# A change to a kernel

A Trainium2 kernel in raw Bass. Each change is traced through the code before it is run; then its result is given, and at the end why.

## The inputs

The reference program's inputs, by name, type and shape:

~~~text
x: float32 [4, 1024, 256]
ctx_1024: float32 [4, 77, 256]
mask_BxSxS2_bk1: bool [4, 1024, 77]
L0_attn_W_kv_down: float32 [256, 128]
L0_attn_W_k_up: float32 [128, 256]
L0_attn_W_v_up: float32 [128, 256]
L0_attn_W_q: float32 [256, 256]
L0_attn_W_q_rope: float32 [256, 32]
L0_attn_W_k_rope: float32 [128, 32]
L0_attn_W_o: float32 [256, 256]
L0_xattn_q_w: float32 [256, 256]
L0_xattn_q_b: float32 [256]
L0_xattn_k_w: float32 [256, 256]
L0_xattn_k_b: float32 [256]
L0_xattn_v_w: float32 [256, 256]
L0_xattn_v_b: float32 [256]
L0_ffn_Wr: float32 [8, 256]
L0_ffn_w1: float32 [8, 256, 512]
L0_ffn_w3: float32 [8, 256, 512]
L0_ffn_w2: float32 [8, 512, 256]
~~~

## The kernel

This version passes the check below. Parts that the changes do not touch are left out, as marked.

~~~python
from contextlib import ExitStack
import numpy as np
import concourse.bass as bass
from concourse import mybir
F32 = mybir.dt.float32
F32R = mybir.dt.float32r
BF16 = mybir.dt.bfloat16
U32 = mybir.dt.uint32
U8 = mybir.dt.uint8
ALU = mybir.AluOpType
ACT = mybir.ActivationFunctionType
AX = mybir.AxisListType
P = 128
B, T, D = 4, 1024, 256
NT = T // P
NH, HD, DR, DC = 16, 16, 32, 128
NS, NSP = 77, 96
E = 8
HG = 4
NG = NH // HG
F = 512
NB = 2 * B * T // P + E
CAP = B * T + P
# ... lines 24 to 29 stand in the diff
MASKED = -1e9 / X_SCALE
CAUSAL = -1e30
WIDE = 256
HALF = T // 2
W_KV, W_Q, W_QR, W_KU, W_VU, W_KR, W_O = 0, 256, 768, 896, 1152, 1408, 1472
W_COLS = 1984
PROJ = ([("x", c, h) for h in range(2) for c in range(2)] + [("qr", 0, h) for h in range(2)]
        + [("ckv", 0, h) for h in range(2)] + [("kr", 0, h) for h in range(2)]
        + [("q", c, h) for c in range(2) for h in range(2)] + [("k", c, h) for c in range(2) for h in range(2)] + [("v", 0, j) for j in range(4)])
N_PROJ = len(PROJ)
N_SPLIT = 14
SPLIT = [sum(name in ("x", "ckv", "q", "k") for name, _, _ in PROJ[:u]) for u in range(N_PROJ)]
ROPE = [u for u in range(N_PROJ) if PROJ[u][0] in ("qr", "kr")]
QK = [u for u in range(N_PROJ) if PROJ[u][0] in ("q", "k")]
VALUES = [u for u in range(N_PROJ) if PROJ[u][0] == "v"]
LAST_PE = ((0, 1), (2, 3), (4,), (5,), (6,), (7,), (8, 9), (10,), (11, 12), (13, 14), (15, 16), (17,))
LAST_ACT = ((0, 1), (2, 3), (), (4,), (6,), (7, 5), (), (10,), (11, 12), (13, 14, 8), (15, 16, 9), (17,))
ROPE_STEPS = ((), ((0, 0),), ((0, 1), (1, 0)), ((1, 1),), ((2, 0),), ((3, 0),), ((2, 1),), ((3, 1),))
S1_UNITS = ([(i, (h, h + 1)) for i in range(NT // 2) for h in range(0, HG, 2)]
            + [(i, (h,)) for i in range(NT // 2, NT) for h in range(HG)])
SECOND = NT // 2 * HG // 2
N_S1 = len(S1_UNITS) + 1
S2_STEPS = [(j, c) for j in range(NT) for c in range(2) if c == 1 or j < NT // 2]
N_S2 = len(S2_STEPS) * HG
N_PV = len(S2_STEPS)
DIAG = [u for u, (j, c) in enumerate(S2_STEPS) if j * P >= c * HALF]
LAG = 1
S1_TIME = [int(t) for t in np.cumsum([0] + [len(hs) * (i + 1) * P + 64 for i, hs in S1_UNITS] + [P])]
S2_TIME = [int(t) for t in np.cumsum([0] + [(c + 1) * HALF - max(j * P, c * HALF) + 64 for j, c in S2_STEPS for _ in range(HG)])]
# ... lines 59 to 65 left out
        self.eng, self.sem, self.base, self.per, self.n = eng, sem, base, per, 0
# ... lines 67 to 70 left out
def layer(nc, x, ctxT, mask, w_all, kwT, qw, vwT, qb, kb, vb, wrT, w1, w3, w2, ident, causal, before,
          numbers, filling, rope, out):
    ctx = ExitStack()
    with ctx:
        top = [16512]
        def at(name, shape, dt, offset=None):
            size = int(np.prod(shape[1:])) * mybir.dt.size(dt)
            if offset is None:
                offset = top[0]
                top[0] += (size + 63) // 64 * 64
            return nc.alloc_sbuf_tensor_at(name, shape, dt, offset=offset)
# ... lines 82 to 84 left out
        def sem(name):
            return ctx.enter_context(nc.semaphore(name))
# ... lines 87 to 92 left out
        one = at("one", [P, P], F32)
        num = at("num", [P, NB], F32)
        kept = top[0]
        cs = at("cs", [2 * DR, T], F32)
        wh = at("wh", [P, W_COLS], F32R)
        wl = at("wl", [P, W_COLS], F32R)
        m_all = at("m_all", [P, 2, B, NSP], F32)
        brow = at("brow", [P, B, NSP], F32)
        vall = at("vall", [NSP, B, D], F32)
        wr = at("wr", [P, 2, NSP], F32)
        vaug = at("vaug", [P, NT, NH, HD + 1], F32)
        nmax = at("nmax", [P, HG * NT], F32)
        nmaxT = at("nmaxT", [HG * NT, P], F32R)
        xa_at = top[0]
        xa = at("xa", [P, NT, D], F32)
        stg = at("stg", [P, 2, 2, HALF], F32R, xa_at)
        ckh = at("ckh", [P, T], F32R)
        ckl = at("ckl", [P, T], F32R)
        r2 = region(16384)
        oT = at("oT", [P, NG, T], F32, r2)
        r1 = region(32768)
# ... lines 114 to 126 stand in the diff
        att = at("att", [P, NT, D], F32, r1 + 8192)
        sc = at("sc", [P, NT, NS], F32, kbs_at)
        keep = at("keep", [P, NT, NS], F32, kbs_at + 2496)
        neg = at("neg", [P, NT, NS], F32, kbs_at + 2 * 2496)
        pxT = at("pxT", [NSP, NT, P], F32, kbs_at + 3 * 2496 + 640)
        after_kbs = top[0]
        px = at("px", [P, NT, NSP], F32)
        x2 = at("x2", [P, NT, W_ROW], F32)
        x2b = at("x2b", [P, NT, W_ROW], F32, r1 - NT * W_ROW * 4 // 64 * 64 - 64)
        ids = at("ids", [P, NT], F32)
        mk = at("mk", [P, NT, NS], U8)
        picks = at("picks", [P, NT, 2], F32)
        bef = at("bef", [P, P], F32)
        oh = at("oh", [P, 3, NT, E], F32)
        run_ = at("run_", [P, NT, E], F32)
        pos = at("pos", [P, NT, E], F32)
        sel = at("sel", [P, 2, NT, E], F32)
        slf = at("slf", [P, 2, NT], F32)
        slots = at("slots", [P, 2, NT], U32)
        exp_at = at("exp_at", [P, E], F32)
# ... lines 147 to 154 left out
        lg = at("lg", [P, 3, NT, E], F32)
        top8 = at("top8", [P, NT, E], F32)
        idx8 = at("idx8", [P, NT, E], U32)
        sl = at("sl", [P, 4, NT], F32)
        set_at = qs_at + 16384
        w_in = at("w_in", [P, W_COLS], F32, r1)
        cst_f = at("cst_f", [P, 2, P], F32, set_at + 13376)
        cxT = at("cxT", [P, 2, B * NS], F32, set_at)
        kw_s = at("kw_s", [P, 2, D], F32, set_at + 2560)
        qw_s = at("qw_s", [P, 2, D], F32, set_at + 4608)
        vw_s = at("vw_s", [P, 2, D], F32, set_at + 6656)
        kxT = at("kxT", [P, 2, B * NS], F32, set_at + 8704)
        bias_s = at("bias_s", [P, 4], F32, set_at + 11264)
        qb_b = at("qb_b", [P, 2, P], F32, set_at + 11328)
        vb_b = at("vb_b", [P, D], F32, set_at + 12352)
        ps = ctx.enter_context(nc.psum_tensor("ps", [P, 8, 512], F32))
        scr_q = nc.dram_tensor("scr_q", [B, 2, D, T], F32)
        scr_k = nc.dram_tensor("scr_k", [B, 2, D, T], F32)
        sums = nc.dram_tensor("sums", [2 * B * T + 2 * E * P, D], F32)
# ... lines 174 to 179 stand in the diff
        with nc.Block() as block:
            @block.sync
            def _(sp):
                sp.dma_start(w_in[:, :], w_all).then_inc(s_w, 16)
                sp.dma_start(idf[:, :], ident).then_inc(s_c, 16)
                sp.dma_start(cst_f[:, :, :], causal).then_inc(s_c, 16)
                sp.dma_start(cs[:, :], rope).then_inc(s_c, 16)
                sp.dma_start(bef[:, :], before).then_inc(s_c, 16)
                sp.dma_start(num[:, :], numbers[:, 0:NB]).then_inc(s_c, 16)
                sp.dma_start(exp_at[:, :], numbers[:, NB:NB + E]).then_inc(s_c, 16)
                sp.dma_start(ids[:, :], numbers[:, NB + E:]).then_inc(s_c, 16)
                sp.wait_ge(s_init, 1)
                sp.dma_start(wr[:, :, 0:E], wrT.rearrange("(c p) e -> p c e", p=P)).then_inc(s_c, 16)
            @block.scalar
            def _(act):
                act.dma_start(cxT[:, :, :], ctxT.rearrange("(c p) n -> p c n", p=P)).then_inc(s_cx, 16)
                act.dma_start(kw_s[:, :, :], kwT.rearrange("(c p) n -> p c n", p=P)).then_inc(s_cx, 16)
                act.dma_start(qw_s[:, :, :], qw.rearrange("(c p) n -> p c n", p=P)).then_inc(s_cx, 16)
                act.dma_start(vw_s[:, :, :], vwT.rearrange("(c p) n -> p c n", p=P)).then_inc(s_cx, 16)
                act.dma_start(bias_s[:, 0:2], qb).then_inc(s_cx, 16)
                act.dma_start(bias_s[:, 2:4], kb).then_inc(s_cx, 16)
                act.dma_start(vb_b[:, :], vb.rearrange("(o n) -> o n", o=1).to_broadcast([P, D])).then_inc(s_cx, 16)
                act.wait_ge(s_w, 16)
                act.activation(wh[:, :], w_in[:, :], ACT.Copy).then_inc(s_wh, 1)
            @block.gpsimd
            def _(pool):
                pool.dma_start(xa[:, :, :], x[0].rearrange("(t p) d -> p t d", p=P)).then_inc(s_x, 16)
                pool.dma_start(xs[E * CAP:ROWS], filling[E * P:]).then_inc(s_sc, 16)
                pool.memset(wr[:, :, :], 0.0).then_inc(s_init, 1)
                pool.memset(m_all[:, :, :, :], 0.0).then_inc(s_init, 1)
                pool.memset(vall[:, :, :], 0.0).then_inc(s_init, 1)
                pool.memset(vaug[:, :, :, HD:HD + 1], 1.0).then_inc(s_init, 1)
                pool.memset(px[:, :, :], 0.0).then_inc(s_init, 1)
# ... lines 213 to 218 stand in the diff
                dve.wait_ge(s_c, 128)
                dve.tensor_copy(cst_b[:, 0, :], idf[:, :]).then_inc(s_wl, 1)
                dve.tensor_copy(cst_b[:, 1:3, :], cst_f[:, :, :]).then_inc(s_wl, 1)
                dve.wait_ge(s_wh, 1)
                dve.tensor_tensor(wl[:, :], w_in[:, :], wh[:, :].bitcast(F32), ALU.subtract).then_inc(s_wl, 1)
        s_pr, s_ph, s_pl = sem("proj_ready"), sem("proj_high"), sem("proj_low")
        s_rr, s_rs, s_vc = sem("rope_psum_read"), sem("rope_done"), sem("v_copied")
        s_stg = [sem(f"stage{i}_saved") for i in range(2)]
        s_qk = [[sem(f"heads_set{p}_half{h}") for h in range(2)] for p in range(2)]
        s_kb = [sem(f"klow_half{h}") for h in range(2)]
        s_s1, s_s1r = sem("scores_for_max"), sem("max_taken")
        s_mx = sem("max_rows_placed")
        s_s2, s_exp, s_pv = sem("scores_ready"), sem("probs_ready"), sem("probs_used")
        s_oT, s_tri, s_seen = sem("heads_out_copied"), sem("later_keys_zeroed"), sem("pool_saw_probs")
        s_xr, s_mk = sem("residual_loaded"), sem("mask_loaded")
        s_t1, s_t1r = sem("attn_turned"), sem("attn_normed")
        s_t2, s_t2h, s_t2l = sem("attnT_ready"), sem("attnT_high"), sem("attnT_low")
        s_t3, s_t3r = sem("y_ready"), sem("y_added")
        s_ve1, s_pow1, s_ln1 = sem("var1_ready"), sem("rstd1_ready"), sem("x1_ready")
# ... lines 238 to 241 left out
        s_t7, s_t7r = sem("xy_ready"), sem("xy_added")
        s_ve2, s_pow2, s_ln2 = sem("var2_ready"), sem("rstd2_ready"), sem("x2_ready")
# ... lines 244 to 250 left out
        s_ones = [sem(f"ones_row_set{p}") for p in range(2)]
# ... lines 252 to 260 left out
        def s2_bank(n):
            return (4, 5, 2, 3)[n % 4] if n >= (NG - 1) * N_S2 or n % N_S2 >= LATE else 4 + n % 2
# ... lines 263 to 265 left out
        assert r1 - kept >= 4 * 2 * E * 2 * F and kas_at == r1 + 32768 and qs_at == r1 + 65536
        w13h = at("w13h", [P, E, 2, 2, F], F32R, kept)
        w13l = at("w13l", [P, E, 2, 2, F], F32R, r1)
        w2s = at("w2s", [P, E, F // P, D], F32, qs_at)
        top[0] = kbs_at
# ... lines 271 to 313 left out
        def over(n, k):
            return n > k if isinstance(n, int) else True
        def last(n):
            return isinstance(n, int) and n == NB - 1
# ... lines 318 to 321 left out
                for k in range(3, 3 + DEEP):
                    steps(DEEP * m + k, k % DEEP, m + k // DEEP)
            steps(NB - 1, DEEP - 1, NB // DEEP - 1)
        def row0(eng, n):
            return eng.value_load(first[0:1, n:n + 1] if isinstance(n, int) else first[0:1, bass.ds(n, 1)],
                                  min_val=0, max_val=ROWS - P)
        with nc.Block() as block:
            @block.gpsimd
            def _(pool):
                def hold(before_):
                    pool.wait_ge(s_held, before_ + 1)
                    pool.tensor_tensor(mark[:, 1:2], nhalf[:, 0:1], nhalf[:, 0:1], ALU.mult).then_inc(s_held, 1)
                pool.tensor_tensor(mark[:, 1:2], nhalf[:, 0:1], nhalf[:, 0:1], ALU.mult).then_inc(s_held, 1)
                def rope_add(b, m):
                    pool.wait_ge(s_rr, b * 4 + m + 1)
                    pool.sem_inc(s_seen, 1)
                    pool.tensor_tensor(rt[:, m % 2, 2, :], rt[:, m % 2, 0, :], rt[:, m % 2, 1, :], ALU.add).then_inc(s_ra, 1)
                def rope_low(b, m):
                    cols = slice(m % 2 * HALF, (m % 2 + 1) * HALF)
                    pool.wait_ge(s_rh, b * 4 + m + 1)
# ... lines 342 to 353 stand in the diff
                    pool.wait_ge(s_exp, (b * NG + g) * N_S2 + (u + 1) * HG)
                    pool.sem_inc(s_seen, 1)
                    pool.affine_select(pT[:, u % 2, :, 0:P], pT[:, u % 2, :, 0:P], pattern=[[0, HG], [1, P]], compare_op=ALU.is_ge,
                                       fill=zero, base=0, channel_multiplier=-1).then_inc(s_tri, 1)
                def batch(b, then):
                    for g in range(NG):
                        for n in range(len(DIAG)):
                            zero_later_keys(b, g, n)
                            if then and g == NG - 1:
                                for m, low_ in ROPE_STEPS[n]:
                                    (rope_low if low_ else rope_add)(b + 1, m)
                        if g == 0:
                            pool.wait_ge(s_sc, b * 2 * NT * 16 + 16)
                            pool.tensor_tensor(mark[:, 0:1], nhalf[:, 0:1], nhalf[:, 0:1], ALU.mult).then_inc(s_left, 1)
                    def power(k, hf, ready, done_sem):
# ... lines 369 to 374 stand in the diff
                        for s in s_stg:
                            pool.wait_ge(s, (b + 1) * 64 + 64)
                        pool.sem_inc(s_seen, 1)
                        pool.dma_start(xa[:, :, :], x[bass.ds((b + 2) % B, 1)].rearrange("o (t p) d -> p (o t) d", p=P)
# ... lines 379 to 384 stand in the diff
                    hold(b)
                    for t in range(NT):
                        for k, rows in enumerate((x2, x2b)):
                            pool.indirect_dma_start(
                                out=xs[:, :], out_offset=bass.IndirectOffsetOnAxis(slots[:, k, t:t + 1], 0),
                                in_=rows[:, t, :], in_offset=None).then_inc(s_sc, 16)
                with pool.Fori(0, B - 1) as b:
                    batch(b, True)
                batch(B - 1, False)
                def send(n, d, uses):
                    pool.wait_ge(s_yc, n + 1)
                    hold(B + n)
                    pool.indirect_dma_start(out=sums[:, :], out_offset=bass.IndirectOffsetOnAxis(ib[:, d, :], 0),
                                            in_=yb[:, d, :], in_offset=None).then_inc(s_ys[d], 16)
                over_blocks(pool, send)
                for q in range(NQ):
                    if q % 2 == 0:
                        pool.wait_ge(s_z[q + 1], 16)
                        pool.wait_ge(s_z2[q + 1], 16)
                        pool.tensor_tensor(z[:, q + 1, :, :], z[:, q + 1, :, :], z2[:, q + 1, :, :], ALU.add).then_inc(s_zo, 1)
# ... lines 405 to 407 left out
            def _(sp):
                def load_heads(b, g, h, scr, dst, parts):
                    p, cols = g % 2, slice(h * HALF, (h + 1) * HALF)
                    for r, part in enumerate(parts):
                        src = scr[bass.ds(b, 1), part, g * HG * HD:(g + 1) * HG * HD, cols]
                        sp.dma_start(dst[r * HD:(r + 1) * HD, p, :, cols].bitcast(F32),
                                     src.rearrange("o (h r) n -> r (o h) n", r=HD)).then_inc(s_qk[p][h], 16)
                def load_q(b, g, h):
                    load_heads(b, g, h, scr_q, qs, (0, 1))
                def load_k(b, g, h):
                    load_heads(b, g, h, scr_k, kas, (0, 0))
                def load_klow(b, g, h):
                    cols = slice(h * HALF, (h + 1) * HALF)
                    for r in range(2):
                        src = scr_k[bass.ds(b, 1), 1, g * HG * HD:(g + 1) * HG * HD, cols]
                        sp.dma_start(kbs[r * HD:(r + 1) * HD, :, cols].bitcast(F32),
                                     src.rearrange("o (h r) n -> r (o h) n", r=HD)).then_inc(s_kb[h], 16)
                def place_rope(dst, part, sem_):
                    for h in range(2):
                        cols = slice(h * HALF, (h + 1) * HALF)
                        for k in range(2):
                            src = rs[:, part + (k if part == 0 else 0), cols].bitcast(F32)
                            sp.dma_start(dst[DR + k * DR:2 * DR + k * DR, :, cols].bitcast(F32),
                                         src.rearrange("p (o n) -> p o n", o=1).to_broadcast([DR, HG, HALF])
                                         ).then_inc(sem_[h], 16)
                def save_part(b, m):
                    name, c, h = PROJ[QK[m]]
                    sp.wait_ge(s_pl, b * N_SPLIT + 7 + m)
                    sp.sem_inc(s_spw, 1)
                    dst = (scr_q if name == "q" else scr_k)[bass.ds(b, 1), :, c * P:(c + 1) * P, h * HALF:(h + 1) * HALF]
# ... lines 438 to 444 stand in the diff
                    place_rope(qs[:, 0], 0, s_qk[0])
                    for m in range(6):
                        save_part(b, m)
                    sp.wait_ge(s_rs, b * 4 + 4)
                    sp.wait_ge(s_pr, b * N_PROJ + QK[3] + 1)
                    place_rope(kas[:, 0], 2, s_qk[0])
                    place_ones(0)
                    for m in range(6, 8):
                        save_part(b, m)
                    for s in s_stg:
                        sp.wait_ge(s, b * 64 + 64)
                    sp.sem_inc(s_spw, 1)
                    for h in range(2):
                        load_q(b, 0, h)
                        load_k(b, 0, h)
                    if first:
                        sp.wait_ge(s_xm, 3)
                        sp.wait_ge(s_xm_read, B + 3)
                    else:
                        sp.wait_ge(s_s2, b * NG * N_S2)
                        sp.sem_inc(s_spw, 1)
                    place_rope(qs[:, 1], 0, s_qk[1])
                    place_rope(kas[:, 1], 2, s_qk[1])
                    place_ones(1)
                    for h in range(2):
                        load_q(b, 1, h)
                        load_k(b, 1, h)
                    if not first:
                        sp.wait_ge(s_t7, b * NT)
                        sp.sem_inc(s_spw, 1)
                    place_rope(kbs, 3, s_kb)
                    for h in range(2):
                        load_klow(b, 0, h)
# ... lines 478 to 484 stand in the diff
                                sp.wait_ge(s_s2, (b * NG + g - 1) * N_S2 + (8 * HG if h == 0 else N_S2))
                                load_klow(b, g, h)
                                if g + 1 < NG:
                                    load_q(b, g + 1, h)
                                    load_k(b, g + 1, h)
                            if g == NG - 1:
                                sp.wait_ge(s_sc, b * 2 * NT * 16 + 16)
                                sp.sem_inc(s_spw, 1)
                                sp.dma_start(x2[:, :, 0:D], x[bass.ds(b, 1)].rearrange("o (t p) d -> p (o t) d", p=P)).then_inc(s_xr, 16)
                                sp.dma_start(mk[:, :, :], mask[bass.ds(b, 1)].rearrange("o (t p) n -> p (o t) n", p=P)).then_inc(s_mk, 16)
                    if then:
                        first_groups(b + 1, False)
                first_groups(0, True)
                with sp.Fori(0, B - 1) as b:
                    batch(b, True)
                batch(B - 1, False)
                def load_wide(e):
                    for k, w in enumerate((w1, w3)):
                        sp.dma_start(w13l[:, e, k, :, :].bitcast(F32), w[e].rearrange("(c p) f -> p c f", p=P)
                                     ).then_inc(s_wst[2 * e + k], 16)
                sp.wait_ge(s_pv, B * NG * N_PV)
# ... lines 506 to 513 left out
                for e in range(E):
                    n_e = sp.value_load(cnti[0:1, 2, e:e + 1].bitcast(U32), min_val=0, max_val=B * T)
# ... lines 516 to 543 left out
            @block.tensor
            def _(pe):
                def products(outp, terms, last=True, first=True):
                    for n, (a, w) in enumerate(terms):
                        ins = pe.matmul(outp, a, w, start=first and n == 0, stop=last and n == len(terms) - 1)
                    return ins
                def parts(ah, al, bh, bl):
                    return [(ah, bh), (al, bh), (ah, bl)]
                def wsl(o, n):
                    return wh[:, o:o + n], wl[:, o:o + n]
                def s1_unit(b, g, n):
                    slot, before_ = s1_slot(g, n)
                    if before_ is not None:
                        pe.wait_ge(s_s1r, b * NG * N_S1 + before_ + 1)
                    if g >= 2 and n < 2 and slot == 2:
                        pe.wait_ge(s_exp, (b * NG + g - 1) * N_S2)
                    if n < N_S1 - 1:
                        i, hs = S1_UNITS[n]
                        for bank, h in enumerate(hs if len(hs) == 2 else hs * 2):
                            k0 = bank * HALF if len(hs) == 1 else 0
# ... lines 564 to 571 stand in the diff
                        ins.then_inc(s_s1, 1)
                    else:
                        pe.wait_ge(s_s1r, b * NG * N_S1 + s1_at(g, n))
                        pe.transpose(ps[0:HG * NT, slot, 0:P], nmax[:, :], idf[:, :]).then_inc(s_s1, 1)
                def s2_unit(b, g, u, h):
                    n = g * N_S2 + u * HG + h
                    j, c = S2_STEPS[u]
                    q0, q1 = max(j * P, c * HALF), (c + 1) * HALF
                    w0 = min(q0, q1 - WIDE)
                    o = ps[:, s2_bank(n), 0:q1 - w0]
                    if g < NG - 1 and u * HG + h == LATE:
                        pe.wait_ge(s_s1r, b * NG * N_S1 + s1_at(g + 2, 0))
                    had = [m for m in range(n) if s2_bank(m) == s2_bank(n)]
# ... lines 585 to 591 stand in the diff
                    q0, q1 = max(j * P, c * HALF), (c + 1) * HALF
                    if u == 0 and g > 0:
                        pe.wait_ge(s_oT, b * NG + g)
                    if u in DIAG:
                        pe.wait_ge(s_tri, (b * NG + g) * len(DIAG) + DIAG.index(u) + 1)
                    else:
                        pe.wait_ge(s_exp, (b * NG + g) * N_S2 + (u + 1) * HG)
                    last = S2_STEPS.index((3, 0)) if c == 0 else N_PV - 1
                    for h in range(HG):
                        ins = pe.matmul(ps[h * 32:h * 32 + HD + 1, 6 + c, q0 - c * HALF:HALF],
                                        vaug[:, j, g * HG + h, :], pT[:, u % 2, h, 0:q1 - q0],
                                        start=j == 0, stop=u == last, tile_position=(0, h * 32))
                    ins.then_inc(s_pv, 1)
                freed = {"v": (s_vc, 4), "qr": (s_rr, 4), "kr": (s_rr, 4)}
                def proj(b, u, first=False):
                    name, c, h = PROJ[u]
                    cols = slice(h * HALF, (h + 1) * HALF)
                    ring = 6 if first else 2
                    if u == 0:
                        pe.wait_ge(s_x, b * 16 + 16)
# ... lines 612 to 631 left out
                    elif name == "k":
                        pe.wait_ge(s_pl, b * N_SPLIT + 6)
                        ins = products(o, parts(*wsl(W_KU + c * P, P), ckh[:, cols], ckl[:, cols]))
                    elif name == "qr":
                        pe.wait_ge(s_pl, b * N_SPLIT + 2 * (h + 1))
                        terms = []
                        for m in range(2):
                            terms += parts(*wsl(W_QR + m * 2 * DR, 2 * DR), xTh[:, m, cols], xTl[:, m, cols])
                        ins = products(o[0:2 * DR, :], terms)
                    elif name == "kr":
                        pe.wait_ge(s_pl, b * N_SPLIT + 6)
                        ins = products(o[0:2 * DR, :], parts(*wsl(W_KR, 2 * DR), ckh[:, cols], ckl[:, cols]))
                    else:
                        for t in range(2):
                            tok = slice((2 * h + t) * P, (2 * h + t + 1) * P)
                            vh, vl = wsl(W_VU, D)
                            ins = products(o[:, t * D:(t + 1) * D], [(ckh[:, tok], vh), (ckl[:, tok], vh), (ckh[:, tok], vl)])
                    ins.then_inc(s_pr, 1)
                def heads_here(b, g, h):
# ... lines 651 to 656 stand in the diff
                        heads_here(b, 0, 0)
                    if n == SECOND:
                        heads_here(b, 0, 1)
                    s1_unit(b, 0, n)
                def attention(b, then):
                    def klow_here(g, h):
                        pe.wait_ge(s_kb[h], b * 160 + 64 + 32 * g)
                    def due(unit, k):
                        all_k = N_S2 - SPARE
                        return k >= FIRST and S1_TIME[unit] / S1_TIME[-1] <= S2_TIME[k] / S2_TIME[all_k]
# ... lines 667 to 672 stand in the diff
                            done = AHEAD
                        pe.wait_ge(s_mx, (b * NG + g + 1) * 16)
                        if g < 2:
                            pe.wait_ge(s_ones[g], b * 16 + 16)
                        klow_here(g, 0)
                        for u in range(N_PV):
                            if u == 8:
                                klow_here(g, 1)
                            for h in range(HG):
                                s2_unit(b, g, u, h)
                                k = u * HG + h
                                while g + 1 < NG and done < N_S1 and due(done, k):
                                    if done == 0:
                                        heads_here(b, g + 1, 0)
                                    if done == SECOND:
                                        heads_here(b, g + 1, 1)
                                    s1_unit(b, g + 1, done)
                                    done += 1
                                assert k < LATE or g + 1 == NG or done == N_S1
                            if then and g == NG - 1:
# ... lines 693 to 698 left out
                        assert g + 1 == NG or done == N_S1
                def batch(b, then):
                    attention(b, then)
                    def fill(*units):
                        if then:
                            for n in units:
                                first_maxima(b + 1, n)
                    pe.wait_ge(s_oT, b * NG + NG)
                    for t in range(NT + 2):
                        if t < NT:
                            if then and t < 2:
# ... lines 710 to 712 left out
                            for g in range(NG):
# ... lines 714 to 723 left out
                        if then and t >= NT:
# ... lines 725 to 735 left out
                    def turn(src, ready, done_sem, copied, between_=()):
                        for t in range(NT):
# ... lines 738 to 743 left out
                            if then and t == 3:
# ... lines 745 to 763 left out
                    for t in range(NT):
# ... lines 765 to 767 left out
                        pe.matmul(ps[:, 2 + t % 2, 0:D], pxT[:, t, :],
                                  vall[:, bass.ds(b, 1), :].rearrange("p o n -> p (o n)"),
                                  start=True, stop=True).then_inc(s_t7, 1)
# ... lines 771 to 784 left out
                    pe.matmul(ps[:, 1, 0:NT * E], one[:, :], picked, start=True, stop=True).then_inc(s_cnt, 1)
                    fill(*range(BEFORE_COUNTS, N_S1))
                    pe.wait_ge(s_cr, b * 2 + 2)
                for u in range(N_PROJ):
# ... lines 789 to 794 left out
                    for m in range(2):
                        ins = pe.matmul(ps[:, c, 0:B * NS], kw_s[:, m, c * P:(c + 1) * P], cxT[:, m, :],
                                        start=m == 0, stop=m == 1)
                    ins.then_inc(s_xk, 1)
                for b in range(B):
                    for m in range(2):
                        ins = pe.matmul(ps[0:NS, 2 + b, 0:D], cxT[:, m, b * NS:(b + 1) * NS], vw_s[:, m, :],
                                        start=m == 0, stop=m == 1)
                    ins.then_inc(s_xk, 1)
                pe.wait_ge(s_xk_read, 2)
                for c in range(2):
                    for q in range(2):
                        ins = pe.matmul(ps[:, c, 0:B * NS], qw_s[:, q, c * P:(c + 1) * P], kxT[:, q, :],
                                        start=q == 0, stop=q == 1)
                    ins.then_inc(s_xm, 1)
                pe.wait_ge(s_qbb, 2)
                pe.wait_ge(s_xm_read, 1)
                for q in range(2):
                    ins = pe.matmul(ps[:, 2, 0:B * NS], qb_b[:, q, :], kxT[:, q, :], start=q == 0, stop=q == 1)
                ins.then_inc(s_xm, 1)
                pe.wait_ge(s_xm_read, B + 3)
                for n in range(N_S1):
                    first_maxima(0, n)
                with pe.Fori(0, B - 1) as b:
                    batch(b, True)
                batch(B - 1, False)
                pe.wait_ge(s_own, 1)
                def turn_rows(n, d, uses):
                    p = d % 2
                    pe.wait_ge(s_xb[d], (uses + 1) * 16)
                    for c in range(2):
                        ins = pe.transpose(ps[:, p, c * P:(c + 1) * P], xb[:, d, c * P:(c + 1) * P], idf[:, :])
                    ins.then_inc(s_xt, 1)
                def expert(n):
                    return pe.value_load(owner[0:1, n:n + 1] if isinstance(n, int) else owner[0:1, bass.ds(n, 1)],
                                         min_val=0, max_val=E - 1)
                def wide(w, e, *at_):
                    return w[(slice(None), bass.ds(e, 1)) + at_ + (slice(None),)].rearrange("p o f -> p (o f)")
                def y_block(n, p, e):
                    pe.wait_ge(s_hc, n + 1)
                    if over(n, 0):
                        pe.wait_ge(s_yc, n)
                    else:
                        pe.wait_ge(s_w2, E * 16)
                    for c in range(F // P):
                        ins = pe.matmul(ps[:, 7, 0:D], hidT[:, p, c, :], wide(w2s, e, c), start=c == 0, stop=c == F // P - 1)
                    ins.then_inc(s_y, 1)
                def block_steps(n, d, uses):
# ... lines 843 to 848 left out
                    for bank, part, done in ((2, 0, s_h1), (4, 1, s_h3)):
                        terms = [(a, w, c) for c in range(2) for a, w in ((xbh, w13h), (xbl, w13h), (xbh, w13l))]
                        for k, (a, w, c) in enumerate(terms):
                            ins = pe.matmul(ps[:, bank + p, :], a[:, p, c, :], wide(w, e, part, c), start=k == 0, stop=k == len(terms) - 1)
# ... lines 853 to 865 left out
            def _(act):
                def proj(b, u, first=False):
                    name, c, h = PROJ[u]
                    cols = slice(h * HALF, (h + 1) * HALF)
                    def high(dst):
                        act.wait_ge(s_pr, b * N_PROJ + u + 1)
# ... lines 872 to 876 left out
                    elif name in "qk":
                        m = QK.index(u)
# ... lines 879 to 885 left out
                    elif name == "v":
                        act.wait_ge(s_pr, b * N_PROJ + u + 1)
                        act.activation(vaug[:, 2 * h:2 * h + 2, :, 0:HD],
                                       proj_bank(u, first).rearrange("p (t h d) -> p t h d", t=2, h=NH), ACT.Copy).then_inc(s_vc, 1)
                def batch(b, then):
                    for g in range(NG):
                        for u, (j, c) in enumerate(S2_STEPS):
                            q0, q1 = max(j * P, c * HALF), (c + 1) * HALF
                            w0 = min(q0, q1 - WIDE)
                            if g * N_PV + u >= 2:
                                act.wait_ge(s_pv, b * NG * N_PV + g * N_PV + u - 1)
                            for h in range(HG):
                                n = g * N_S2 + u * HG + h
                                act.wait_ge(s_s2, b * NG * N_S2 + n + 1)
                                act.activation(pT[:, u % 2, h, 0:q1 - q0], ps[:, s2_bank(n), q0 - w0:q1 - w0], ACT.Exp,
                                               scale=ATT_SCALE).then_inc(s_exp, 1)
                            if then and g == NG - 1:
                                for m in LAST_ACT[u]:
                                    proj(b + 1, m)
                        act.wait_ge(s_pv, (b * NG + g + 1) * N_PV)
# ... lines 906 to 914 left out
                    if then:
                        proj(b + 1, VALUES[0])
                        proj(b + 1, VALUES[1])
                    def copies(ready, dst, done_sem, between_=()):
                        for t in range(NT):
# ... lines 920 to 922 left out
                            if then and t == 3:
# ... lines 924 to 937 left out
                for u in range(N_PROJ):
# ... lines 939 to 974 left out
                for q in range(NQ):
                    act.dma_start(z2[:, q, :, :], sums[B * T + q * QT * P:B * T + (q + 1) * QT * P].rearrange(
# ... lines 977 to 983 left out
            def _(dve):
                def proj(b, u, first=False):
# ... lines 986 to 995 left out
                    elif name in "qk":
                        m = QK.index(u)
                        low(stg[:, m % 2, 1, :], stg[:, m % 2, 0, :])
                    elif name in ("qr", "kr"):
                        m = ROPE.index(u)
                        dve.wait_ge(s_pr, b * N_PROJ + u + 1)
                        if m >= 2:
                            dve.wait_ge(s_rs, b * 4 + m - 1)
# ... lines 1004 to 1006 left out
                def maxima(b, g, n):
                    slot, _ = s1_slot(g, n)
                    dve.wait_ge(s_s1, b * NG * N_S1 + s1_at(g, n) + 1)
                    if n < N_S1 - 1:
                        i, hs = S1_UNITS[n]
                        k = hs[0] * NT + i
                        if len(hs) == 2:
                            dve.tensor_reduce(nmax[:, k:k + NT + 1:NT], ps[:, slot:slot + 2, 0:(i + 1) * P],
                                              AX.X, ALU.max, negate=True).then_inc(s_s1r, 1)
                        else:
                            dve.tensor_reduce(nmax[:, k:k + 1],
                                              ps[:, slot:slot + 2, :].rearrange("p s n -> p (s n)")[:, 0:(i + 1) * P],
                                              AX.X, ALU.max, negate=True).then_inc(s_s1r, 1)
                    else:
                        if g > 0:
                            dve.wait_ge(s_mx, (b * NG + g) * 16)
                        dve.tensor_copy(nmaxT[:, :], ps[0:HG * NT, slot, 0:P]).then_inc(s_s1r, 1)
                def batch(b, then):
                    step = Steps(dve, s_dve, b, DVE_STEPS)
                    m = 0
                    def maxima_to(end):
                        nonlocal m
                        while then and m < end:
                            maxima(b + 1, 0, m)
                            m += 1
                    for g in range(1, NG):
                        for n in range(N_S1):
                            maxima(b, g, n)
                    if then:
# ... lines 1036 to 1039 left out
                    dve.wait_ge(s_s2, (b + 1) * NG * N_S2)
# ... lines 1041 to 1109 left out
                    for t in range(NT):
                        dve.wait_ge(s_t7, b * NT + t + 1)
# ... lines 1112 to 1117 left out
                        if t == NT // 2 + 2:
                            norm(1, 0, x2, s_pow2, s_ln2)
                    variance(1, 1, s_ve2)
                    maxima_to(7)
                    norm(1, 1, x2, s_pow2, s_ln2)
# ... lines 1123 to 1168 left out
                    for k, rows in enumerate((x2, x2b)):
                        dve.tensor_tensor(rows[:, :, D:D + 1], top8[:, :, k:k + 1], g_of, ALU.mult)
                        dve.tensor_scalar(rows[:, :, D + 1], ids[:, :], float(k * B * T), None, ALU.add).then_inc(s_meta, 1)
# ... lines 1172 to 1178 left out
                    step(dve.tensor_scalar(ids[:, :], ids[:, :], float(T), None, ALU.add))
# ... lines 1180 to 1182 left out
                    for e in range(E):
                        ins = dve.tensor_tensor_scan(run_[:, :, e], one[:, 0:NT], tot[:, :, e], taken[:, e:e + 1], ALU.mult, ALU.add)
# ... lines 1185 to 1202 left out
                for u in range(N_PROJ):
# ... lines 1204 to 1207 left out
                dve.wait_ge(s_init, 8)
# ... lines 1209 to 1212 left out
                for b in range(B):
                    dve.wait_ge(s_xk, 3 + b)
                    dve.tensor_tensor(vall[0:NS, b, :], ps[0:NS, 2 + b, 0:D], vb_b[0:NS, :],
                                      ALU.add).then_inc(s_xm_read, 1)
                for c in range(2):
                    dve.wait_ge(s_xm, c + 1)
                    dve.tensor_copy(m_all[:, c, :, 0:NS],
                                    ps[:, c, 0:B * NS].rearrange("p (b n) -> p b n", b=B)).then_inc(s_xm_read, 1)
                dve.wait_ge(s_xm, 3)
                dve.tensor_copy(brow[:, :, 0:NS],
                                ps[:, 2, 0:B * NS].rearrange("p (b n) -> p b n", b=B)).then_inc(s_xm_read, 1)
# ... lines 1224 to 1237 left out
                step(dve.tensor_tensor_scan(cnt[:, 1, :], one[:, 0:E], cnt[:, 0, :], 0.0, ALU.mult, ALU.add))
# ... lines 1239 to 1305 left out
def rope_tables():
    inv = (np.float32(1.0) / np.power(np.float32(10000.0), np.arange(0, DR, 2, dtype=np.float32) / np.float32(DR))).astype(np.float32)
    ang = np.outer(np.arange(T, dtype=np.float32), inv).astype(np.float32)
    c, s = np.cos(ang).astype(np.float32).T, np.sin(ang).astype(np.float32).T
# ... lines 1310 to 1312 left out
def kernel(**inputs):
# ... lines 1314 to 1319 left out
    numbers[:, NB + E:] = np.arange(T, dtype=np.float32).reshape(NT, P).T
    filling = np.zeros((2 * E * P, W_ROW), np.float32)
    filling[:, D + 1] = 2 * B * T + np.arange(2 * E * P)
# ... lines 1323 to 1327 left out
    arrays = {
        "x": a["x"], "ctxT": a["ctx_1024"].transpose(2, 0, 1).reshape(D, B * NS), "mask": a["mask_BxSxS2_bk1"],
        "w_all": w_all, "kwT": a["L0_xattn_k_w"].T, "qw": a["L0_xattn_q_w"], "vwT": a["L0_xattn_v_w"].T,
        "qb": a["L0_xattn_q_b"].reshape(2, P).T, "kb": a["L0_xattn_k_b"].reshape(2, P).T, "vb": a["L0_xattn_v_b"], "wrT": a["L0_ffn_Wr"].T,
        "ident": np.eye(P, dtype=np.float32), "causal": np.stack([tri, tri.T], 1),
# ... lines 1333 to 1338 left out
    args["out"] = nc.dram_tensor("out", (B, T, D), F32, kind="ExternalOutput").ap()
# ... lines 1340 to 1342 left out
~~~

## The check

Each version is built for the chip and then run in the instruction-level simulator with its race detector on. The run must end, and the outputs must be finite and agree with the reference within bounds. A version can fail by a data race, a semaphore race, a deadlock, NaN or inf, wrong values, a read of memory that it has not written, or a refusal by the build. The simulator fills memory that was never written with NaN and refuses most reads of bytes that still belong to an earlier tile.

## Change 1, to the kernel above

~~~diff
--- before.py
+++ after.py
@@ -24,6 +24,7 @@
 ROWS = E * CAP + E * P
 W_ROW = D + 2
 KROWS = 2 * (HD + DR)
+MROW = P - 1
 ATT_SCALE = 1.0 / float(np.sqrt(HD + DR))
 X_SCALE = 1.0 / 16.0
 EPS = 1e-5
@@ -114,13 +115,13 @@
         rs = at("rs", [DR, 4, T], F32R, r1 + 16384)
         pT = at("pT", [P, 2, HG, HALF], F32, r1)
         kas_at = region(32768)
-        kas = at("kas", [KROWS + 1, 2, HG, T], F32R, kas_at)
+        kas = at("kas", [P, 2, HG, T], F32R, kas_at)
         xTh = at("xTh", [P, 2, T], F32R, kas_at)
         xTl = at("xTl", [P, 2, T], F32R, kas_at + 8192)
         qs_at = region(32768)
-        qs = at("qs", [KROWS + 1, 2, HG, T], F32R, qs_at)
+        qs = at("qs", [P, 2, HG, T], F32R, qs_at)
         kbs_at = region(16384)
-        kbs = at("kbs", [KROWS, HG, T], F32R, kbs_at)
+        kbs = at("kbs", [P, HG, T], F32R, kbs_at)
         rt = at("rt", [DR, 2, 3, HALF], F32, qs_at)
         x1T = at("x1T", [P, 2, NT, P], F32, r1)
         x2T = at("x2T", [P, 2, NT, P], F32, r1)
@@ -174,6 +175,7 @@
         xs = nc.dram_tensor("xs", [ROWS, W_ROW], F32)
         s_x, s_sc = sem("x_loaded"), sem("rows_sorted")
         s_w, s_cx, s_c = sem("w_loaded"), sem("ctx_loaded"), sem("consts_loaded")
+        s_zero, s_zk, s_zl = sem("unused_rows_zeroed"), sem("unused_keys_zeroed"), sem("unused_klow_zeroed")
         s_wh, s_wl, s_init = sem("w_high_done"), sem("w_low_done"), sem("init_done")
         s_qbb, s_xk, s_xk_read = sem("qb_spread"), sem("xk_ready"), sem("xk_read")
         s_xm, s_xm_read = sem("xm_ready"), sem("xm_read")
@@ -213,6 +215,13 @@
                 pool.memset(one[:, :], 1.0).then_inc(s_init, 1)
                 pool.memset(taken[:, :], 0.0).then_inc(s_init, 1)
                 pool.memset(nhalf[:, :], -0.5).then_inc(s_init, 1)
+                pool.wait_ge(s_init, 8)
+                pool.memset(kbs[KROWS:MROW, :, :].bitcast(F32), 0.0).then_inc(s_zl, 1)
+                pool.wait_ge(s_zl, 1)
+                pool.memset(qs[KROWS:MROW, 0, :, :].bitcast(F32), 0.0).then_inc(s_zero, 1)
+                pool.wait_ge(s_zero, 1)
+                pool.memset(kas[KROWS:MROW, 1, :, :].bitcast(F32), 0.0).then_inc(s_zero, 1)
+                pool.wait_ge(s_zero, 2)
             @block.vector
             def _(dve):
                 dve.memset(ps[:, 6:8, :], 0.0).then_inc(s_wl, 1)
@@ -342,12 +351,25 @@
                     pool.sem_inc(s_seen, 1)
                     pool.tensor_tensor(rs[:, m // 2 * 2 + 1, cols], rt[:, m % 2, 2, :], rs[:, m // 2 * 2, cols].bitcast(F32),
                                        ALU.subtract).then_inc(s_rs, 1)
+                def zero_keys(b):
+                    pool.wait_ge(s_pr, b * N_PROJ + QK[3] + 1)
+                    pool.sem_inc(s_seen, 1)
+                    pool.wait_ge(s_rs, b * 4 + 4)
+                    pool.sem_inc(s_seen, 1)
+                    pool.memset(kas[KROWS:MROW, 0, :, :].bitcast(F32), 0.0).then_inc(s_zk, 1)
+                    pool.wait_ge(s_zk, b + 1)
+                    pool.sem_inc(s_seen, 1)
                 for m in range(4):
                     rope_add(0, m)
                     rope_low(0, m)
+                zero_keys(0)
                 for s in s_stg:
                     pool.wait_ge(s, 64)
                 pool.dma_start(xa[:, :, :], x[1].rearrange("(t p) d -> p t d", p=P)).then_inc(s_x, 16)
+                pool.wait_ge(s_xm, 3)
+                pool.wait_ge(s_xm_read, B + 3)
+                pool.memset(qs[KROWS:MROW, 1, :, :].bitcast(F32), 0.0).then_inc(s_zero, 1)
+                pool.wait_ge(s_zero, 3)
                 zero = pool.to_reg(0.0)
                 def zero_later_keys(b, g, n):
                     u = DIAG[n]
@@ -369,6 +391,10 @@
                         half = slice(hf * NT // 2, (hf + 1) * NT // 2)
                         pool.wait_ge(ready, b * 2 + hf + 1)
                         pool.tensor_tensor(rstd[:, k, half], ve[:, k, half], nhalf[:, half], ALU.pow).then_inc(done_sem, 1)
+                    if then:
+                        pool.wait_ge(s_tri, (b + 1) * NG * len(DIAG))
+                        pool.sem_inc(s_seen, 1)
+                        zero_keys(b + 1)
                     power(0, 0, s_ve1, s_pow1)
                     power(0, 1, s_ve1, s_pow1)
                     if then:
@@ -379,6 +405,14 @@
                                        ).then_inc(s_x, 16)
                     power(1, 0, s_ve2, s_pow2)
                     power(1, 1, s_ve2, s_pow2)
+                    if then:
+                        pool.wait_ge(s_t7, (b + 1) * NT)
+                        pool.sem_inc(s_seen, 1)
+                        pool.wait_ge(s_pow2, (b + 1) * 2)
+                        pool.sem_inc(s_seen, 1)
+                        pool.memset(kbs[KROWS:MROW, :, :].bitcast(F32), 0.0).then_inc(s_zl, 1)
+                        pool.wait_ge(s_zl, b + 2)
+                        pool.sem_inc(s_seen, 1)
                     pool.wait_ge(s_meta, b * 2 + 2)
                     pool.wait_ge(s_x2b, b + 1)
                     pool.wait_ge(s_slot, b * 2 + 2)
@@ -438,7 +472,7 @@
                     sp.dma_start(dst.rearrange("o s p n -> p (o s) n"), stg[:, m % 2, :, :].bitcast(F32)
                                  ).then_inc(s_stg[m % 2], 16)
                 def place_ones(p):
-                    sp.dma_start(kas[KROWS:KROWS + 1, p, :, :].bitcast(F32), one[0:HG * T // P, :]).then_inc(s_ones[p], 16)
+                    sp.dma_start(kas[MROW:P, p, :, :].bitcast(F32), one[0:HG * T // P, :]).then_inc(s_ones[p], 16)
                 def first_groups(b, first):
                     sp.wait_ge(s_rs, b * 4 + 2)
                     sp.sem_inc(s_spw, 1)
@@ -478,7 +512,7 @@
                 def batch(b, then):
                     for g in range(NG):
                         sp.wait_ge(s_s1r, b * NG * N_S1 + s1_at(g + 1, 0))
-                        sp.dma_start(qs[KROWS:KROWS + 1, g % 2, :, :].bitcast(F32),
+                        sp.dma_start(qs[MROW:P, g % 2, :, :].bitcast(F32),
                                      nmaxT[:, :].bitcast(F32)).then_inc(s_mx, 16)
                         if g >= 1:
                             for h in range(2):
@@ -564,8 +598,8 @@
                             k1 = min(k0 + HALF, (i + 1) * P)
                             diag = k1 == (i + 1) * P
                             n_k = max(k1 - k0, WIDE)
-                            ins = pe.matmul(ps[:, slot + bank, 0:n_k], qs[0:KROWS, g % 2, h, i * P:(i + 1) * P],
-                                            kas[0:KROWS, g % 2, h, k0:k0 + n_k], start=True, stop=not diag)
+                            ins = pe.matmul(ps[:, slot + bank, 0:n_k], qs[0:MROW, g % 2, h, i * P:(i + 1) * P],
+                                            kas[0:MROW, g % 2, h, k0:k0 + n_k], start=True, stop=not diag)
                             if diag and bank == 1:
                                 for own in range(0 if len(hs) == 2 else 1, 2):
                                     ins = pe.matmul(ps[:, slot + own, i * P - k0:k1 - k0], idb, mask_q, start=False, stop=True)
@@ -585,7 +619,7 @@
                     if had:
                         pe.wait_ge(s_exp, b * NG * N_S2 + had[-1] + 1)
                     pe.matmul(o, kas[:, g % 2, h, j * P:(j + 1) * P], qs[:, g % 2, h, w0:q1], start=True, stop=False)
-                    pe.matmul(o, kbs[:, h, j * P:(j + 1) * P], qs[0:KROWS, g % 2, h, w0:q1],
+                    pe.matmul(o, kbs[0:MROW, h, j * P:(j + 1) * P], qs[0:MROW, g % 2, h, w0:q1],
                               start=False, stop=True).then_inc(s_s2, 1)
                 def pv_step(b, g, u):
                     j, c = S2_STEPS[u]
@@ -651,6 +685,9 @@
                     pe.wait_ge(s_qk[g % 2][h], b * 192 + (128 if g < 2 else 192))
                 def first_maxima(b, n):
                     if n == 0:
+                        pe.wait_ge(s_zk, b + 1)
+                        if isinstance(b, int) and b == 0:
+                            pe.wait_ge(s_zero, 1)
                         pe.wait_ge(s_vc, b * 4 + 4)
                         if not isinstance(b, int) or b > 0:
                             pe.wait_ge(s_t3r, b * NT)
@@ -667,6 +704,9 @@
                     for g in range(NG):
                         done = 0
                         if g == 0:
+                            pe.wait_ge(s_zl, b + 1)
+                            if isinstance(b, int) and b == 0:
+                                pe.wait_ge(s_zero, 3)
                             heads_here(b, 1, 0)
                             for done in range(AHEAD):
                                 s1_unit(b, 1, done)
~~~

### Trace

1. The diff, hunk by hunk.
- MROW = 127 is added; KROWS stays 2*(16+32) = 96.
- kas, qs and kbs grow to 128 partitions at the same offsets and bytes per partition.
- Three semaphores are added: s_zero, s_zk and s_zl.
- First block, Pool: memsets of rows 96..126 of kbs, of qs set 0 and of kas set 1.
- Second block, Pool: zero_keys(b) for kas set 0, then a memset of qs set 1.
- Pool batch: zero_keys(b + 1) before the power steps, and a kbs memset after power(1, 1).
- SP: the ones row and the maxima row move from row 96 to row 127.
- PE: contractions go from 96 to 127 rows in s1 and in the klow product; the high product takes all 128 rows.
- PE: first_maxima waits s_zk and, conditionally, s_zero 1. attention waits s_zl and, conditionally, s_zero 3.

2. Space and legality. An SBUF tensor takes the same bytes on every partition, so [97, ...] becoming [128, ...] does not move `top`. Each memset starts at partition 96, a quadrant start, and covers 31 rows, to 126. Matmul operands of 127 or 128 rows start at partition 0. The row DMAs move one partition of 4096 fp32, matching `one[0:HG * T // P, :]` = 32 x 128. Nothing is illegal here.

3. Does the product keep its value? In s2 the high product adds rows 96..126, which are zero times zero, and row 127, which is ones times the negated maxima. The s1 and klow products stop at 127 and leave row 127 out, as rows 0:96 formerly left out row 96. The arithmetic holds if each zero is in place before its reader.

4. First block counts. The eight memsets wr, m_all, vall, vaug, px, one, taken and nhalf make s_init 8, so `pool.wait_ge(s_init, 8)` is met. Then kbs gives s_zl = 1, qs set 0 gives s_zero = 1, and kas set 1 gives s_zero = 2, with a wait after each. The context loads on ACT go to set_at = qs_at + 16384, which is qs set 1; the memset touches set 0 only. w_in sits at r1 and takes 7936 bytes, short of kas_at = r1 + 32768. No overlap appears.

5. kas set 0. Its 16384 bytes are xTh and xTl on all partitions, so zeros must follow the last projection reading them. PROJ positions are x 0..3, qr 4..5, ckv 6..7, kr 8..9, q 10..13, k 14..17, v 18..21. QK[3] = 13, and zero_keys waits `s_pr >= b*22 + 14`. Units k and v use ckh and ckl. LAST_PE issues 0..17 in order, and the Trainium skill's TensorE page says matmuls complete in program order, so the last xT read is covered.
For b = 0, s_zk becomes 1 and first_maxima(0, 0) waits 1. In the loop zero_keys(b + 1) makes it b + 2, and first_maxima(b + 1, 0) waits b + 2. At b = 2 that is 4, for batch 3. These agree.

6. Can zero_keys(b + 1) hang Pool? PE issues unit 13 in step u = 9 of the last group, with no dependence on the later power steps. s_rs reaches (b + 1)*4 + 4 from Pool's own rope_low calls in that group; the s_tri wait is on Pool's own increments. It proceeds.

7. kbs. sc, keep and neg share it on all 128 partitions; pxT uses 96 partitions. The memset waits `s_t7 >= (b+1)*NT`, the point at which SP already reloads rows of the same tensors. PE waits s_zl b + 1: 1 for batch 0, and 2, 3, 4 for the later batches, matching `pool.wait_ge(s_zl, b + 2)`. Some writers in this region are in left-out lines; the printed ones are ordered.

8. qs set 0. rt covers partitions 0..31 only, so rows 96..126 survive from the first block. w2s reuses the bytes after attention. For first_maxima the call `for n in range(N_S1): first_maxima(0, n)` passes the Python integer 0, so `isinstance(b, int) and b == 0` holds and the s_zero 1 wait is emitted. That reader is covered.

9. qs set 1. The memset follows `pool.wait_ge(s_xm, 3)` and `pool.wait_ge(s_xm_read, B + 3)` = 7. Reads of cxT, kw_s, qw_s, vw_s, kxT, qb_b and vb_b precede those counts: four vall adds, two m_all copies and one brow copy make 7. The write is safe against the setup data. It raises s_zero to 3.

10. Who waits for that 3? On PE only attention does: `if isinstance(b, int) and b == 0: pe.wait_ge(s_zero, 3)`. PE runs batches as `with pe.Fori(0, B - 1) as b: batch(b, True)` followed by `batch(B - 1, False)`. In the loop b is the runtime loop value; the kernel itself uses `bass.ds(b, 1)` with it, and separates the cases by `not isinstance(b, int) or b > 0`. For the traced loop body isinstance is false. For the last call b = 3, an int but not 0. Batch 0 is never called with a Python 0 here. So is the wait emitted at all? On neither path.

11. Does another wait order the memset before PE's read? In batch 0, g = 0, PE waits s_zl >= 1, met in the first block. Then comes heads_here(0, 1, 0), which waits `s_qk[1][0] >= 128`, fed by SP's DMAs. SP's first_groups(0, True) waits s_rs, s_pr, s_stg, s_xm and s_xm_read; the Pool one among them, s_rs, is raised before the memset. Then `s1_unit(b, 1, done)` reads `qs[0:MROW, 1, h, ...]`, waiting at most on s_s1r from DVE or, for g >= 2, on s_exp.
s_zk >= 1 was raised by zero_keys(0), earlier in Pool order than the qs memset. Pool does wait s_zero 3 before its first s_tri increment, but PE takes s_tri only in pv_step, after the AHEAD units. The first read is therefore unordered.

12. Timing may still favour the memset: both sides start from s_xm_read = 7, and PE does the N_S1 units of first_maxima(0) before attention. That is not an order. The engines are independent, and the Trainium skill's architecture page calls unsynchronized concurrent access to the same memory a hazard. The write of qs[96:127, 1] by Pool and the PE read of those rows have no chain between them.

13. Remaining places. kas set 1 is zeroed in the first block, with the block's end and s_zl's position unaffected. place_ones writes row 127, disjoint from 96..126. The maxima DMA to row 127 is awaited through s_mx as before.

14. Weighing. Counts on s_zk and s_zl agree, no cycle appears, and values would be right if the zeros land. The one fault is that the s_zero 3 guard is tested on a loop register and so vanishes, leaving Pool's memset of qs set 1 unordered with the first scores of group 1 in batch 0. The forecast is a data race reported there; NaN or stale values would follow only on an unlucky schedule.

Verdict before the run: it fails with a data race (chance of passing: 7 in 100).

### Result

The version failed with a data race.

~~~text
RaceCondition: Single-core race (core 0)
READ(qs_76) without proper synchronization with prior op WRITE(qs_76) which is Pool instruction #30, but this READ is only synchronized with Pool instructions through #28.
Prior Instruction I-254 :  PL Memset wait:S[xm_read]>=7 out=[dt.float32@qs_76_set+790528:[[8192, 31], [1, 4096]]] mode=Const constant=0  update:S[unused_rows_zeroed]++1
Current Instruction I-1912 :  PE Matmult wait:S[heads_set1_half0]>=R[PE_tmp_1909] out=[dt.float32@ps_set+1024:[[4096, 128], [1, 256]]] in=[dt.float32r@kas_73_set+4096:[[8192, 127], [1, 256]], dt.float32r@qs_76_set+4096:[[8192, 127], [1, 128]]] start_tensor_calc=True stop_tensor_calc=False tile_size=(128, 128) tile_position=(0, 0) 
~~~

## Trying a fix

Step 10 found it. Pool #30, I-254, is the `qs[KROWS:MROW, 1, :, :]` memset; I-1912 is the group 1 score matmul, carrying only the `heads_set1_half0` wait and ordered through Pool #28. The repair tried here emits `pe.wait_ge(s_zero, 3)` for the loop's register-valued b.

~~~diff
--- before.py
+++ after.py
@@ -706,6 +706,5 @@
                         if g == 0:
                             pe.wait_ge(s_zl, b + 1)
-                            if isinstance(b, int) and b == 0:
-                                pe.wait_ge(s_zero, 3)
+                            pe.wait_ge(s_zero, 3)
                             heads_here(b, 1, 0)
                             for done in range(AHEAD):
~~~

The wait now precedes `heads_here(b, 1, 0)` and every AHEAD unit, so the set 1 memset is ordered before its first reader. s_zero ends at 3 and is never lowered, so later batches pass at once, and Pool reaches 3 without needing attention, so no cycle arises. The remaining risk is a hidden race in the repeated kas or kbs zeroing, whose neighbours are partly left out; the printed counts agree. Chance of passing: 87 in 100.

The patched version passed the check.

The run confirms that the unconditional `pe.wait_ge(s_zero, 3)` cures the fault under the race detector, and that the zeroing of `kas` and `kbs`, which the forecast feared, hides no second fault there; the patched version was not run on a chip. The change is kept whole. The wait is repeated in every batch, but from the second on it is already met and adds no order. No other printed place needs mending.

## Why change 1 failed

The deciding rule, from the message and the Trainium skill's architecture page, is that engines are ordered only by semaphores. Before the change no matmul of the first scores read `qs` or `kas` past row 95, and those rows came through SP's DMAs under the `heads_here` waits, so no such guard was needed.

The order is missing on a chip too. The harm there is likely none, not run: the matching `kas` rows 96..126 of set 1 are already zero, so finite leftovers add zero.

The trace in hindsight. The forecast was right. Step 10 decided it, on the values with which the two traced calls reach the guard, and step 11 then found no other chain, which the message confirms. Step 11's list of SP's waits leaves out `s_pl`, waited in `save_part`; nothing printed makes that a chain to the memset. Recounted: `s_xm_read` 7, `s_init` 8, unit 13 at u = 9, eight DIAG steps; these hold. Step 6 leaned on left-out lines for where PE issues the projections, and step 7 said that some writers are left out. The patched version settles the doubts on `s_zk`, `s_zl` and hanging for the simulator only.

To carry over. When a wait is emitted under a Python test on the batch index, check with which values each traced call reaches it: a body traced once in a runtime loop, plus a last call with 3, never takes `isinstance(b, int) and b == 0`.
